# A change to a kernel

A Trainium2 kernel in Tile for eight cores. Each change is traced through the code before it is run; then its result is given, and at the end why.

## The inputs

From the reference program:

~~~python
kernel_name = 'mk_vit_tower_d1_tok_img1024_r4_315dd4'
~~~

The reference program's inputs, by name, type and shape, before any split over the cores:

~~~text
x: bfloat16 [32, 64, 64, 3]
L0_tok_weight: bfloat16 [256, 768]
L0_attn_Wq: bfloat16 [256, 1024]
L0_attn_Wk: bfloat16 [256, 1024]
L0_attn_Wv: bfloat16 [256, 1024]
L0_attn_Wo: bfloat16 [1024, 256]
L0_attn_bo: bfloat16 [256]
L0_ffn_gate_w: bfloat16 [256, 8]
L0_ffn_gate_b: bfloat16 [8]
L0_ffn_w1: bfloat16 [8, 256, 512]
L0_ffn_b1: bfloat16 [8, 512]
L0_ffn_w2: bfloat16 [8, 256, 512]
L0_ffn_b2: bfloat16 [8, 512]
L0_ffn_wg: bfloat16 [8, 512, 512]
L0_ffn_bg: bfloat16 [8, 512]
L0_ffn_w3: bfloat16 [8, 512, 256]
L0_ffn_b3: bfloat16 [8, 256]
~~~

## The kernel

This version passes the check below.

~~~python
from contextlib import ExitStack
import concourse.tile as tile
from concourse import mybir
BF = mybir.dt.bfloat16
F16 = mybir.dt.float16
F32 = mybir.dt.float32
F32R = mybir.dt.float32r
I32 = mybir.dt.int32
U32 = mybir.dt.uint32
ALU = mybir.AluOpType
ACTF = mybir.ActivationFunctionType
AX = mybir.AxisListType
GROUPS = [list(range(8))]
CORES = ("core_a", "core_b", "hbm")
SCALE = 1.0 / ((1.0 / 256**0.5) * 768**0.5)
EPS = 1e-5
BANK = 2048
def input_shard_spec():
    e = (CORES, None)
    return {
        "x": (CORES, None, None, None),
        "L0_ffn_w1": (CORES, None, None),
        "L0_ffn_b1": e,
        "L0_ffn_w2": (CORES, None, None),
        "L0_ffn_b2": e,
        "L0_ffn_wg": (CORES, None, None),
        "L0_ffn_bg": e,
        "L0_ffn_w3": (CORES, None, None),
    }
def kernel(tc: tile.TileContext, ins: dict, outs: list) -> None:
    nc = tc.nc
    out = outs[0]
    with (
        tc.sbuf_pool(name="sb", bufs=1) as sb,
        tc.psum_pool(name="ps", bufs=1) as ps,
        tc.manual_schedule(),
    ):
        def S(name, shape, dt=BF):
            return sb.tile(shape, dt, name=name)
        def P(name, bank, shape, dt=F32):
            return ps.tile(shape, dt, name=name, offset=bank * BANK)
        V, A, G, T = nc.vector, nc.scalar, nc.gpsimd, nc.tensor
        def load(name, key, rearr, shape, eng, **kw):
            t = S(name, shape)
            h = ins[key]
            src = h[tuple(slice(None) for _ in h.shape)]
            eng.dma_start(out=t[:], in_=src.rearrange(rearr, **kw))
            return t
        xt = S("xt", [64, 768])
        wn = S("wn", [128, 2, 768])
        nc.sync.dma_start(out=xt[:], in_=ins["x"][:, :, :, :].rearrange("b (s r) w h -> (b s) (r w h)", r=4))
        wsrc = ins["L0_tok_weight"][:, :].rearrange("(a p) d -> p a d", p=128)
        for n in range(3):
            nc.sync.dma_start(out=wn[:, :, 256 * n : 256 * n + 256], in_=wsrc[:, :, 256 * n : 256 * n + 256])
        wq = load("wq", "L0_attn_Wq", "(k p) n -> p k n", [128, 2, 1024], nc.sync, p=128)
        wk = load("wk", "L0_attn_Wk", "(k p) n -> p k n", [128, 2, 1024], nc.sync, p=128)
        brow = S("brow", [14, 128])
        nc.sync.dma_start(out=brow[12:14, :], in_=ins["L0_attn_bo"][:].rearrange("(f p) -> f p", p=128))
        for n, k in enumerate(("L0_ffn_b1", "L0_ffn_b2", "L0_ffn_bg")):
            nc.sync.dma_start(out=brow[4 * n : 4 * n + 4, :], in_=ins[k][:, :].rearrange("o (f p) -> (o f) p", p=128))
        wv = load("wv", "L0_attn_Wv", "(k p) n -> p k n", [128, 2, 1024], nc.sync, p=128)
        wo = load("wo", "L0_attn_Wo", "(k p) n -> p k n", [128, 8, 256], nc.sync, p=128)
        gw = load("gw", "L0_ffn_gate_w", "(k p) n -> p k n", [128, 2, 8], nc.sync, p=128)
        gbb = S("gbb", [64, 8])
        nc.sync.dma_start(out=gbb[:], in_=ins["L0_ffn_gate_b"][:].unsqueeze(0).broadcast_to([64, 8]))
        w2 = load("w2", "L0_ffn_w2", "o (k p) n -> p (o k) n", [128, 2, 512], nc.sync, p=128)
        w1 = load("w1", "L0_ffn_w1", "o (k p) n -> p (o k) n", [128, 2, 512], nc.sync, p=128)
        wg = load("wg", "L0_ffn_wg", "o (k p) n -> p (o k) n", [128, 4, 512], nc.sync, p=128)
        w3 = load("w3", "L0_ffn_w3", "o (k p) n -> p (o k) n", [128, 4, 256], nc.sync, p=128)
        zt = S("zt", [128, 512])
        for n in range(2):
            V.memset(zt[:, 256 * n : 256 * n + 256], 0.0)
        xq = S("xq", [128, 4, 320])
        for q in range(4):
            V.memset(xq[:, q], 0.0)
        scr = S("scr", [1, 2], F32)
        V.memset(scr[:], 0.0)
        epsb = S("epsb", [128, 1], F32)
        V.memset(epsb[:], EPS)
        A.preload_act_table_set("natural_log_exp_and_others")
        eps1 = S("eps1", [128, 1], F32)
        V.memset(eps1[:], EPS / SCALE**2)
        def warm(name, bank, *cols):
            d = P(name, bank, [128, 512])
            for n in cols:
                T.matmul(d[:, 0:n], zt[:, 0:128], zt[:, 0:n], start=True, stop=True)
        idf = S("idf", [128, 128], F32)
        idb = S("idb", [128, 128])
        G.memset(idf[:], 0.0)
        G.affine_select(out=idf[:], in_=idf[:], compare_op=ALU.not_equal, fill=1.0, base=0, pattern=[[-1, 128]], channel_multiplier=1)
        V.tensor_copy(idb[:], idf[:])
        half = S("half", [128, 1], F32)
        G.memset(half[:], -0.5)
        pidx = S("pidx", [128, 1], I32)
        G.iota(pidx[:], pattern=[[0, 1]], base=0, channel_multiplier=1)
        kio = S("kio", [128, 4, 16], F32)
        G.iota(kio[:], pattern=[[0, 4], [1, 16]], base=0, channel_multiplier=0, allow_small_or_imprecise_dtypes=True)
        eio = S("eio", [64, 8], F32)
        G.iota(eio[:], pattern=[[1, 8]], base=0, channel_multiplier=0, allow_small_or_imprecise_dtypes=True)
        qbd = S("qbd", [128, 8, 4, 2, 16], F32)
        G.memset(qbd[:], 0.0)
        qmask = S("qmask", [64, 16], F32)
        tmask = S("tmask", [128, 4, 2, 16])
        V.memset(tmask[:], 0.0)
        V.tensor_reduce(out=qmask[:], in_=idf[:64, :64].rearrange("p (t q) -> p q t", t=4), axis=AX.X, op=ALU.add)
        qi = S("qi", [128, 1], I32)
        V.tensor_scalar(out=qi[:], in0=pidx[:], scalar1=15, scalar2=None, op0=ALU.bitwise_and)
        qf = S("qf", [128, 1], F32)
        V.tensor_copy(qf[:], qi[:])
        mneg = S("mneg", [128, 4, 16])
        V.tensor_scalar(out=mneg[:], in0=kio[:], scalar1=qf[:], scalar2=-1e30, op0=ALU.is_gt, op1=ALU.mult)
        yP = S("yP", [128, 2, 64], F32)
        yrest = S("yrest", [128, 2, 64], F32)
        ysq = S("ysq", [128, 2, 64], F32)
        yps = S("yps", [128, 3, 2, 128])
        yss = S("yss", [128, 2, 2, 128])
        yr = S("yr", [128, 2, 128], F32R)
        gwx = S("gwx", [128, 2, 9])
        web = S("web", [128, 128])
        dmat = S("dmat", [128, 4, 128])
        weq = S("weq", [128, 8, 16])
        b3 = S("b3", [128, 256])
        for t in (yps[:], yss[:], yr[:].bitcast(F32), web[:], weq[:], b3[:], dmat[:]):
            G.memset(t, 0.0)
        G.memset(gwx[:, :, 8:9], 1.0 / 256)
        onesb = S("onesb", [128, 128])
        G.memset(onesb[:], 1.0 / 256)
        idr = S("idr", [128, 128], F32R)
        onesr = S("onesr", [128, 128], F32R)
        G.memset(onesr[:].bitcast(F32), 1.0 / 256)
        meanw = S("meanw", [128, 2], F32R)
        V.memset(meanw[:].bitcast(F32), 1.0 / 256)
        nc.sync.dma_start(out=b3[0:8], in_=ins["L0_ffn_b3"][:, :])
        warm("wm0", 3, *[256] * 10, *[32] * 8)
        for t in range(4):
            G.tensor_copy(tmask[:, t, int(t == 1), :], idf[:, 16 * t : 16 * t + 16])
        G.tensor_copy(idr[:], idf[:])
        nidb = S("nidb", [128, 128])
        G.tensor_scalar(out=nidb[:], in0=idf[:], scalar1=-1.0, scalar2=None, op0=ALU.mult)
        V.tensor_copy(
            xq[0:64, :, 64:256].rearrange("n q (r c) -> n q r c", r=4), xt[:].rearrange("n (r q c) -> n q r c", r=4, q=4)
        )
        px = [P(f"px{u}", 2 + 3 * u, [128, 3, 2, 16, 2]) for u in range(2)]
        even, odd = (idb[:, :64].rearrange("p (m d) -> p d m", d=2)[:, d, :] for d in range(2))
        xT = S("xT", [128, 7, 64])
        V.memset(xT[:, 6], 0.0)
        wT = S("wT", [128, 6, 256])
        wsh = S("wsh", [128, 6], F16)
        def wturn(c):
            pw = P(f"pw{c}", (0, 1, 6, 7, 0, 1)[c], [128, 256], BF)
            for a in range(2):
                T.transpose(pw[:, a * 128 : a * 128 + 128], wn[:, a, c * 128 : c * 128 + 128], idb[:])
            with nc.allow_low_precision(reason="the sum is rounded once, at the end"):
                if c not in (1, 4):
                    V.tensor_scalar(out=wT[:, c], in0=pw[:], scalar1=1.0, scalar2=0.0, op0=ALU.mult, op1=ALU.add, accum_out=wsh[:, c : c + 1])
                else:
                    A.activation(wT[:, c], pw[:], ACTF.Copy, accum_out=wsh[:, c : c + 1])
        for t, lo, sel in ((0, 64, even), (2, 128, odd)):
            for q in range(4):
                T.matmul(px[q // 2][:, t, q % 2], xq[:, q, lo : lo + 128], sel, start=True, stop=True)
        for q in range(4):
            for n, (lo, sel) in enumerate(((192, even), (0, odd))):
                T.matmul(px[q // 2][:, 1, q % 2], xq[:, q, lo : lo + 128], sel, start=n == 0, stop=n == 1)
        xTn = S("xTn", [128, 6, 64])
        def half_of(t, u, g):
            return t[:, 0:6].rearrange("p (g c) (n q) -> p g c q n", g=2, q=4)[:, g, :, 2 * u : 2 * u + 2]
        for u in range(2):
            for g in range(2):
                (A.copy, V.tensor_copy)[u](half_of(xT, u, g), px[u][:, :, :, :, g])
        def xneg(u):
            for g in range(2):
                A.mul(half_of(xTn, u, g), px[u][:, :, :, :, g], -1.0 / 256)
        xneg(0)
        for c in range(6):
            wturn(c)
            if c == 1:
                xneg(1)
        pxT = P("pxT", 3, [128, 2, 64])
        def xmm(c):
            for k in range(2):
                T.matmul(
                    pxT[:, k], wT[:, c, k * 128 : k * 128 + 128], xT[:, c], start=c + k == 0, stop=c == 5, skip_group_check=True
                )
        def mean(c):
            T.matmul(
                pxT[:], wsh[:, c : c + 1].broadcast_to([128, 128]), xTn[:, c].unsqueeze(1).broadcast_to([128, 2, 64]),
                start=False, stop=c == 5, skip_group_check=True,
            )
        for c in range(4):
            xmm(c)
        for c in range(4):
            mean(c)
        for c in range(4, 6):
            xmm(c)
            mean(c)
        every = [S(f"every{k}", [128, 8, 64]) for k in range(2)]
        yin = S("yin", [128, 4, 256])
        fin = S("fin", [64, 8, 256])
        aparts = ((0, 0, 32), (0, 32, 64), (1, 0, 64))
        parts = ((0, 2, 0, 32), (2, 3, 32, 16), (3, 4, 48, 16))
        yparts = [yin[:, a:b] for a, b, _, _ in parts]
        fparts = [fin[p : p + n] for _, _, p, n in parts]
        stack = ExitStack()
        cc = stack.enter_context(
            tc.collective(replica_groups=GROUPS, shared_outs=[*(every[k][:, :, a:b] for k, a, b in aparts), *yparts, *fparts], sems=8)
        )
        s_ag, s_a2a, s_fin = cc.sems[0:3], cc.sems[3:6], (cc.sems[6], cc.sems[7], cc.sems[7])
        x2 = S("x2", [128, 2, 4, 2, 16])
        xc1 = S("xc1", [128, 2, 64], F32)
        x2v = x2[:].rearrange("p k i d q -> p (k i) d q")
        x4 = xc1[:].rearrange("p k (i q) -> p (k i) q", i=4)
        V.tensor_copy(x2[:, :, :, 0, :], pxT[:].rearrange("p k (i q) -> p k i q", i=4))
        V.tensor_copy(xc1[:], pxT[:])
        xsq = S("xsq", [128, 2, 4, 2, 16], F32R)
        A.activation(xsq[:].rearrange("p k i d q -> p (k i) d q"), x4.unsqueeze(2).broadcast_to([128, 8, 2, 16]), ACTF.Square)
        V.tensor_tensor(out=x2v[:, :, 1, :], in0=x4, in1=x2v[:, :, 0, :], op=ALU.subtract)
        xhd = S("xhd", [128, 2, 4, 2, 16])
        for d in range(2):
            G.tensor_copy(xhd[:, :, :, d, :], x2[:, :, :, 0, :])
        kT = S("kT", [128, 8, 64], F32)
        lnv = S("lnv", [128, 65], F32)
        rsa = S("rsa", [128, 66], F32)
        rsb, rsv = rsa[:, 0:64], rsa[:, 64:66]
        def project(w, p, c0, c1, parts=(0, 1)):
            for n in parts:
                for c in range(c0, c1):
                    for k in range(2):
                        T.matmul(
                            p[:, c - c0], w[:, k, c * 128 : c * 128 + 128], x2[:, k, :, n, :],
                            start=n + k + c - c0 == 0, stop=n + k == 2, skip_group_check=True,
                        )
        pq = [P(f"pq{u}", 6 + u, [128, 4, 4, 16]) for u in range(2)]
        project(wq, pq[0], 0, 4, (0,))
        project(wq, pq[1], 4, 8, (0,))
        project(wq, pq[0], 0, 4, (1,))
        pvar = P("pvar", 5, [128, 66])
        for k in range(2):
            T.matmul(
                pvar[:, 0:64].rearrange("p (i q) -> p i q", i=4), onesr[:], xsq[:, k, :, 0, :],
                start=k == 0, stop=k == 1, skip_group_check=True,
            )
        def qcopy(u, copy):
            for j in range(2):
                copy(qbd[64 * j : 64 * j + 64, 4 * u : 4 * u + 4, :, j, :], pq[u][64 * j : 64 * j + 64])
        def rstd(a, b):
            A.activation(lnv[:, a:b], pvar[:, a:b], ACTF.Ln, bias=eps1[:])
            A.activation(rsa[:, a:b], lnv[:, a:b], ACTF.Exp, scale=-0.5)
        qcopy(0, V.tensor_copy)
        rstd(0, 64)
        project(wq, pq[1], 4, 8, (1,))
        qcopy(1, A.copy)
        pk = [P(f"pk{u}", u, [128, 4, 64]) for u in range(2)]
        def kscale(u):
            V.tensor_tensor(out=kT[:, 4 * u : 4 * u + 4], in0=pk[u][:], in1=rsb.unsqueeze(1).broadcast_to([128, 4, 64]), op=ALU.mult)
        project(wk, pk[0], 0, 4)
        kscale(0)
        pscs = [P(f"psc{u}", 2 + u, [128, 4, 16]) for u in range(2)]
        for u in range(2):
            T.matmul(pscs[u][:], idb[:], mneg[:], start=True, stop=True)
        project(wk, pk[1], 4, 8)
        kscale(1)
        for k in range(2):
            T.matmul(
                pvar[:, 64:66], xsq[:, k].rearrange("p i d q -> p (i d q)"), meanw[:],
                start=False, stop=k == 1, skip_group_check=True,
            )
        rstd(64, 65)
        G.tensor_scalar(out=rsv[:, 1:2], in0=rsv[:, 0:1], scalar1=0.125, scalar2=None, op0=ALU.mult)
        def scores(u):
            for c in range(4):
                for i in range(4):
                    T.matmul(
                        pscs[u][32 * i : 32 * i + 32, c, :], qbd[:, 4 * u + c, i], kT[:, 4 * u + c, 16 * i : 16 * i + 16],
                        start=False, stop=True, skip_group_check=True, tile_position=(0, 32 * i),
                    )
        pvs = []
        vh = S("vh", [128, 2, 4, 128], F16)
        vl = S("vl", [128, 2, 4, 128], F16)
        def vmm2(n, a, b, bank):
            p = P(f"pvd{n}{a}", bank, [128, b - a, 128])
            for k in range(2):
                T.matmul(
                    p[:], xhd[:, k].rearrange("p i d q -> p (i d q)"),
                    wv[:, k, n * 512 + 128 * a : n * 512 + 128 * b], start=k == 0, stop=k == 1,
                )
            return p
        def vlow(p, a, b):
            V.scalar_tensor_tensor(
                out=vl[:, 0, a:b], in0=p[:], scalar=rsv[:, 0:1], in1=vh[:, 0, a:b], op0=ALU.mult, op1=ALU.subtract
            )
        def vmm(n):
            pv = P(f"pv{n}", 5 - n, [128, 4, 128])
            for k in range(2):
                T.matmul(pv[:], x2[:, k], wv[:, k, n * 512 : n * 512 + 512], start=k == 0, stop=k == 1)
            pvs.append(pv)
        def two(t):
            return t.unsqueeze(2).broadcast_to([128, 4, 2, 16])
        sm_ = []
        for u in range(2):
            d = {n: S(f"{n}{u}", [128, 4], F32) for n in ("mx", "sm", "ri")}
            d.update({n: S(f"{n}{u}", [128, 4, 16], F32) for n in ("sc", "ex", "pr")})
            d["phl"] = S(f"phl{u}", [128, 4, 2, 16], F16)
            d["ph16"], d["pl16"] = (d["phl"][:, :, n] for n in range(2))
            d.update({n: S(f"{n}{u}", [128, 4, 32], F16) for n in ("pTh", "pTl")})
            sm_.append(d)
        def bc(t):
            return t[:].unsqueeze(2).broadcast_to([128, 4, 16])
        def s_max(u):
            V.tensor_reduce(out=sm_[u]["mx"][:], in_=pscs[u][:], axis=AX.X, op=ALU.max)
        def s_sub(u):
            V.tensor_tensor(out=sm_[u]["sc"][:], in0=pscs[u][:], in1=bc(sm_[u]["mx"]), op=ALU.subtract)
            A.activation(sm_[u]["ex"][:], sm_[u]["sc"][:], ACTF.Exp, scale=rsv[:, 1:2])
        def s_sum(u):
            V.tensor_reduce(out=sm_[u]["sm"][:], in_=sm_[u]["ex"][:], axis=AX.X, op=ALU.add)
        def s_rec(u):
            V.reciprocal(sm_[u]["ri"][:], sm_[u]["sm"][:])
        def s_mul(u):
            V.tensor_tensor(out=sm_[u]["ph16"], in0=sm_[u]["ex"][:], in1=bc(sm_[u]["ri"]), op=ALU.mult)
            G.tensor_tensor(out=sm_[u]["pr"][:], in0=sm_[u]["ex"][:], in1=bc(sm_[u]["ri"]), op=ALU.mult)
            G.tensor_tensor(out=sm_[u]["pl16"], in0=sm_[u]["pr"][:], in1=sm_[u]["ph16"], op=ALU.subtract)
        def s_turn(u, a, b):
            V.transpose(sm_[u][b][:], a)
        scores(0)
        scores(1)
        pb = P("pb", 6, [128, 14], BF)
        T.transpose(pb[:], brow[:], idb[:14, :14])
        vmm(0)
        vmm(1)
        pvd1 = vmm2(1, 0, 4, 6)
        pvd0 = vmm2(0, 0, 2, 7)
        s_max(0)
        s_sub(0)
        bcol = S("bcol", [128, 14], F32)
        A.copy(bcol[:], pb[:])
        mbs = S("mbs", [128, 64], F32)
        hTc = S("hTc", [128, 2, 64], F32)
        for k in range(2):
            G.tensor_scalar(
                out=hTc[:, k], in0=xc1[:, k], scalar1=SCALE, scalar2=bcol[:, 12 + k : 13 + k], op0=ALU.mult, op1=ALU.add
            )
        s_max(1)
        s_sub(1)
        s_sum(0)
        s_rec(0)
        s_sum(1)
        s_mul(0)
        s_rec(1)
        s_mul(1)
        s_turn(0, two(sm_[0]["ph16"]), "pTh")
        s_turn(1, two(sm_[1]["ph16"]), "pTh")
        for n in range(2):
            A.mul(vh[:, n], pvs[n][:], rsv[:, 0:1])
        v32 = S("v32", [128, 4, 128], F32)
        A.mul(v32[:], pvd1[:], rsv[:, 0:1])
        G.tensor_tensor(out=vl[:, 1], in0=v32[:], in1=vh[:, 1], op=ALU.subtract)
        poT = P("poT", 7, [128, 2, 64])
        pa = [P("pa0", 0, [128, 2, 32, 16]), P("pa1", 2, [128, 2, 32, 16])]
        def pvmm(vx, name, first, chunks):
            for c in chunks:
                for j in range(2):
                    for i in range(4):
                        T.matmul(
                            pa[i // 2][64 * j : 64 * j + 64, i % 2, c, :],
                            vx[32 * i : 32 * i + 32, c // 4, c % 4, 64 * j : 64 * j + 64],
                            sm_[c // 4][name][32 * i : 32 * i + 32, c % 4, 16 * j : 16 * j + 16],
                            start=first and c == chunks[0], stop=True, skip_group_check=True, tile_position=(32 * i, 64 * j),
                        )
        ah = S("ah", [128, 8, 4, 16], F16)
        al = S("al", [128, 8, 4, 16], F16)
        HALVES = (4, 0)
        CS = (4, 5, 6, 7, 0, 1, 2, 3)
        def apart(u, c, n=4):
            src = pa[u][:, :, c : c + n]
            return src, *(t[:, c : c + n, 2 * u : 2 * u + 2].rearrange("p c i q -> p i c q") for t in (ah, al))
        def lowpart(u, c, n):
            src, hi, lo = apart(u, c, n)
            V.tensor_tensor(out=lo, in0=src, in1=hi, op=ALU.subtract)
        pvmm(vh, "pTh", True, range(8))
        vlow(pvd0, 0, 2)
        pvd0 = vmm2(0, 2, 4, 5)
        for c in HALVES:
            src, hi, lo = apart(0, c)
            A.copy(hi, src)
            src, hi, lo = apart(1, c)
            V.tensor_copy(hi, src)
        def wout(a, first, chunks):
            for n, c in enumerate(chunks):
                for k in range(2):
                    T.matmul(
                        poT[:, k], wo[:, c, 128 * k : 128 * k + 128], a[:, c],
                        start=first and n + k == 0, stop=n == 7, skip_group_check=True,
                    )
        wout(ah, True, CS)
        A.preload_act_table_set("abs_reciprocal_sqrt_and_small")
        vlow(pvd0, 2, 4)
        yA = S("yA", [128, 2, 64], F32)
        yb = S("yb", [128, 2, 64])
        sqA = S("sqA", [128, 2, 64])
        xcA = S("xcA", [128, 2, 64], F32)
        m2 = S("m2", [128, 64], F16)
        rs2 = S("rs2", [128, 64], F32)
        mine = [S(f"mine{k}", [128, 64]) for k in range(2)]
        pmean = P("pmean", 5, [128, 64])
        pmsq = P("pmsq", 4, [128, 64])
        pcg = P("pcg", 5, [128, 8])
        warm("wm6", 6, 512, 512)
        s_turn(1, sm_[1]["phl"][:].rearrange("p c d q -> p c (d q)"), "pTl")
        V.tensor_tensor(out=yb[:], in0=poT[:], in1=hTc[:], op=ALU.add)
        V.tensor_tensor(out=sqA[:], in0=yb[:], in1=yb[:], op=ALU.mult)
        s_turn(0, sm_[0]["phl"][:].rearrange("p c d q -> p c (d q)"), "pTl")
        V.tensor_tensor(out=yA[:], in0=poT[:], in1=hTc[:], op=ALU.add)
        for k in range(2):
            T.matmul(pmean[:], onesb[:], yb[:, k], start=k == 0, stop=k == 1)
        pvmm(vl, "pTl", False, CS[:4])
        for k in range(2):
            T.matmul(pmsq[:], onesb[:], sqA[:, k], start=k == 0, stop=False)
        A.activation(m2[:], pmean[:], ACTF.Square)
        T.matmul(pmsq[:], nidb[:], m2[:], start=False, stop=True)
        V.tensor_tensor(out=xcA[:], in0=yA[:], in1=pmean[:].unsqueeze(1).broadcast_to([128, 2, 64]), op=ALU.subtract)
        A.activation(rs2[:], pmsq[:], ACTF.Abs_reciprocal_sqrt, bias=epsb[:])
        pvmm(vl, "pTl", False, CS[4:])
        lowpart(0, 0, 4)
        for k in range(2):
            V.tensor_tensor(out=mine[k][:], in0=xcA[:, k], in1=rs2[:], op=ALU.mult)
        agi = [
            cc.remote_dma_broadcast_einops(every[k][:, :, a:b], mine[k][:, a:b], remote_sem=s_ag[n], repeat="R p t -> S p R t")
            for n, (k, a, b) in enumerate(aparts)
        ]
        pmb = P("pmb", 5, [128, 64])
        for c in range(6):
            T.matmul(pmb[:], wsh[:, c : c + 1].broadcast_to([128, 128]), xT[:, c], start=c == 0, stop=c == 5)
        warm("wm8", 6, 512, 512)
        af = S("af", [128, 2, 4, 16], F32)
        src, hi, lo = apart(0, 4)
        A.copy(af[:], src)
        A.mul(mbs[:], pmb[:], SCALE / 256)
        G.tensor_tensor(out=lo, in0=af[:], in1=hi, op=ALU.subtract)
        lowpart(1, 0, 4)
        lowpart(1, 4, 4)
        A.activation(scr[:, 1:2], scr[:, 0:1], ACTF.Silu)
        wout(al, False, range(8))
        for k in range(2):
            T.matmul(pcg[:], onesb[:], gw[:, k], start=k == 0, stop=k == 1)
        V.tensor_tensor(out=yP[:], in0=poT[:], in1=hTc[:], op=ALU.add)
        ncg = S("ncg", [64, 8], F32)
        G.tensor_copy(gwx[:, :, 0:8], gw[:])
        V.tensor_scalar(out=ncg[:], in0=pcg[0:64], scalar1=-256.0, scalar2=None, op0=ALU.mult)
        A.copy(yps[:, 0, :, 0:64], yP[:])
        A.activation(ysq[:], yP[:], ACTF.Square)
        A.copy(yss[:, 0, :, 0:64], ysq[:])
        V.tensor_tensor(out=yrest[:], in0=yP[:], in1=yps[:, 0, :, 0:64], op=ALU.subtract)
        V.tensor_copy(yps[:, 1, :, 0:64], yrest[:])
        V.tensor_tensor(out=yps[:, 2, :, 0:64], in0=yrest[:], in1=yps[:, 1, :, 0:64], op=ALU.subtract)
        V.tensor_tensor(out=yss[:, 1, :, 0:64], in0=ysq[:], in1=yss[:, 0, :, 0:64], op=ALU.subtract)
        G.tensor_tensor(
            out=yr[:, :, 0:64], in0=yP[:], in1=mbs[:].unsqueeze(1).broadcast_to([128, 2, 64]), op=ALU.add
        )
        z = S("z", [128, 4, 512])
        x2s = S("x2s", [128, 4, 512])
        def first_mm(f, k):
            if k == 0:
                p12[f] = P(f"p2_{f}", (6, 4, 2, 6)[f], [128, 512]), P(f"p1_{f}", (0, 1, 3, 0)[f], [128, 512])
            for p, w in zip(p12[f], (w2, w1)):
                T.matmul(p[:], w[:, k, f * 128 : f * 128 + 128], every[k][:], start=k == 0, stop=k == 1)
        def first_ev(f):
            p2, p1 = p12[f]
            A.activation(x2s[:, f], p2[:], ACTF.Identity, bias=bcol[:, 4 + f : 5 + f])
            V.scalar_tensor_tensor(out=z[:, f], in0=p1[:], scalar=bcol[:, f : f + 1], in1=x2s[:, f], op0=ALU.add, op1=ALU.mult)
        p12 = {}
        def first(f):
            if f == 0:
                p12[f] = P("p2_0", 6, [128, 512]), P("p1_0", 0, [128, 512])
                for n, (k, a, b) in enumerate(aparts):
                    cc.wait_inc(s_ag[n], agi[n], acquire=[every[k][:, :, a:b]])
                    for p, w in zip(p12[f], (w2, w1)):
                        T.matmul(
                            p[:].rearrange("p (r t) -> p r t", r=8)[:, :, a:b], w[:, k, 0:128], every[k][:, :, a:b],
                            start=n == 0, stop=k == 1, skip_group_check=True,
                        )
            else:
                for k in range(2):
                    first_mm(f, k)
            first_ev(f)
        for f in range(3):
            first(f)
        pg = P("pg", 5, [128, 10])
        for n in range(3):
            for k in range(2):
                T.matmul(pg[:, 0:9], yps[:, n, k], gwx[:, k], start=n + k == 0, stop=n + k == 3)
        pgq = P("pgq", 7, [128, 2])
        for n in range(2):
            for k in range(2):
                T.matmul(pgq[:], yss[:, n, k], onesb[:, 0:2], start=n + k == 0, stop=n + k == 2)
        lg = S("lg", [64, 8], F32)
        raw = S("raw", [64, 9], F32)
        ve3 = S("ve3", [64, 1], F32)
        rs3 = S("rs3", [64, 1], F32)
        V.tensor_copy(raw[:], pg[0:64, 0:9])
        V.scalar_tensor_tensor(out=ve3[:], in0=raw[:, 8:9], scalar=raw[:, 8:9], in1=pgq[0:64, 0:1], op0=ALU.mult, op1=ALU.subtract)
        V.tensor_scalar(out=ve3[:], in0=ve3[:], scalar1=-1.0, scalar2=EPS, op0=ALU.mult, op1=ALU.add)
        G.tensor_tensor(out=rs3[:], in0=ve3[:], in1=half[0:64], op=ALU.pow)
        first(3)
        s = S("s", [128, 4, 4, 8, 16])
        pgs = [P(f"pg{g}", (2, 3, 5, 7)[g], [128, 512]) for g in range(4)]
        def gmm(g, f):
            T.matmul(pgs[g][:], wg[:, f, g * 128 : g * 128 + 128], z[:, f], start=f == 0, stop=f == 3)
        for g in range(4):
            gmm(g, 0)
        for g in range(4):
            for f in range(1, 4):
                gmm(g, f)
        V.scalar_tensor_tensor(out=raw[:, 0:8], in0=ncg[:], scalar=raw[:, 8:9], in1=raw[:, 0:8], op0=ALU.mult, op1=ALU.add)
        V.scalar_tensor_tensor(out=lg[:], in0=raw[:, 0:8], scalar=rs3[:], in1=gbb[:], op0=ALU.mult, op1=ALU.add)
        m8 = S("m8", [64, 8], F32)
        V.max(m8[:], lg[:])
        i8 = S("i8", [64, 8], U32)
        V.max_index(i8[:], m8[:], lg[:])
        i8f = S("i8f", [64, 2], F32)
        V.tensor_copy(i8f[:], i8[:, 0:2])
        dm = S("dm", [64, 1], F32)
        V.tensor_tensor(out=dm[:], in0=m8[:, 0:1], in1=m8[:, 1:2], op=ALU.subtract)
        th = S("th", [64, 1], F32)
        def silu(g, lo, hi):
            A.activation(
                s[:, g, lo:hi].rearrange("p t r q -> p r t q"),
                pgs[g][:].rearrange("p (r t q) -> p r t q", r=8, t=4)[:, :, lo:hi],
                ACTF.Silu, bias=bcol[:, 8 + g : 9 + g],
            )
        silu(0, 0, 4)
        A.activation(th[:], dm[:], ACTF.Tanh, scale=0.5)
        silu(1, 0, 4)
        silu(2, 0, 4)
        silu(3, 0, 2)
        silu(3, 2, 4)
        pp = S("pp", [64, 2], F32)
        V.tensor_scalar(out=pp[:, 0:1], in0=th[:], scalar1=0.5, scalar2=0.5, op0=ALU.mult, op1=ALU.add)
        V.tensor_scalar(out=pp[:, 1:2], in0=th[:], scalar1=-0.5, scalar2=0.5, op0=ALU.mult, op1=ALU.add)
        we = S("we", [64, 8], F32)
        we2 = S("we2", [64, 8], F32)
        V.tensor_scalar(out=we[:], in0=eio[:], scalar1=i8f[:, 0:1], scalar2=pp[:, 0:1], op0=ALU.is_equal, op1=ALU.mult)
        V.tensor_scalar(out=we2[:], in0=eio[:], scalar1=i8f[:, 1:2], scalar2=pp[:, 1:2], op0=ALU.is_equal, op1=ALU.mult)
        V.tensor_tensor(out=we[:], in0=we[:], in1=we2[:], op=ALU.add)
        V.tensor_copy(web[0:64, 0:8], we[:])
        V.tensor_tensor(
            out=weq[0:64], in0=we[:].unsqueeze(2).broadcast_to([64, 8, 16]),
            in1=qmask[:].unsqueeze(1).broadcast_to([64, 8, 16]), op=ALU.mult,
        )
        pys = [P(f"py{t}", (4, 0, 1, 6)[t], [128, 256]) for t in range(4)]
        ysend = S("ysend", [128, 4, 256])
        def down(g, t):
            T.matmul(pys[t][:], s[:, g, t], w3[:, g], start=g == 0, stop=g == 3)
        weT = S("weT", [128, 128])
        pwe = P("pwe", 2, [128, 128])
        pD = P("pD", 3, [128, 4, 32])
        incs = []
        def send(u):
            a, b = parts[u][0:2]
            incs.append(cc.remote_dma_broadcast_einops(
                yin[:, a:b], ysend[:, a:b], remote_sem=s_a2a[u], rearrange="R (S q) t h -> S (R q) t h", sizes={"q": 16},
            ))
        for g in range(2):
            for t in range(2):
                down(g, t)
        T.matmul(pwe[:], web[:], idb[:], start=True, stop=True)
        T.matmul(pD[:], weq[:].rearrange("p r q -> p (r q)"), tmask[:], start=True, stop=True)
        V.tensor_copy(weT[:], pwe[:])
        V.tensor_copy(dmat[:, 0:2, 0:32], pD[:, 0:2])
        V.tensor_copy(dmat[:, 2, 32:48], pD[:, 2, 0:16])
        V.tensor_copy(dmat[:, 3, 48:64], pD[:, 3, 0:16])
        for g in range(2, 4):
            for t in range(2):
                down(g, t)
        V.tensor_copy(ysend[:, 0], pys[0][:])
        A.copy(ysend[:, 1], pys[1][:])
        send(0)
        for g in range(4):
            down(g, 2)
        V.tensor_copy(ysend[:, 2], pys[2][:])
        send(1)
        py3 = [pys[3], P("py3b", 5, [128, 64])]
        for e, (a, b) in enumerate(((0, 192), (192, 256))):
            for g in range(4):
                T.matmul(py3[e][:, 0 : b - a], s[:, g, 3], w3[:, g, a:b], start=g == 0, stop=g == 3)
            (V.tensor_copy, A.copy)[e](ysend[:, 3, a:b], py3[e][:, 0 : b - a])
        send(2)
        om = [S(f"om{u}", [64, 256]) for u in range(3)]
        def rest(p, lo, hi):
            T.matmul(p[:], weT[:], b3[:, lo:hi], start=True, stop=True)
            for k in range(lo // 128, hi // 128):
                T.matmul(
                    p[:, 128 * k - lo : 128 * k - lo + 128], yr[:, k], idr[:], start=False, stop=True, skip_group_check=True
                )
        pres = P("pres", 7, [128, 256])
        rest(pres, 0, 256)
        res = S("res", [64, 256], F32)
        A.copy(res[:], pres[0:64])
        accs = (
            ((P("pc0a", 3, [128, 128]), 0, 128), (P("pc0b", 2, [128, 128]), 128, 256)),
            ((P("pc1", 1, [128, 256]), 0, 256),),
            ((P("pc2a", 0, [128, 128]), 0, 128), (P("pc2b", 4, [128, 128]), 128, 256)),
        )
        for u in (0, 2):
            rest(*accs[u][1])
        def combine(u):
            a, b, p0, n = parts[u]
            cc.wait_inc(s_a2a[u], incs[u], acquire=[yparts[u]])
            lead = slice(p0 // 32 * 32, p0 + n)
            for m, (p, lo, hi) in enumerate(accs[u]):
                for t in range(a, b):
                    T.matmul(
                        p[:], dmat[:, t], yin[:, t, lo:hi], start=m == 0 and t == a, stop=t == b - 1, skip_group_check=True
                    )
                if m == 0:
                    V.tensor_tensor(out=om[u][lead, lo:hi], in0=p[lead], in1=res[lead, lo:hi], op=ALU.add)
                else:
                    A.copy(om[u][lead, lo:hi], p[lead])
            incs.append(
                cc.remote_dma_broadcast_einops(fparts[u], om[u][p0 : p0 + n], remote_sem=s_fin[u], repeat="R p h -> S p R h")
            )
        for u in range(3):
            combine(u)
        cc.wait_inc(s_fin[0], incs[3], acquire=[fparts[0]])
        cc.wait_inc(s_fin[1], incs[4] + incs[5], acquire=fparts[1:])
        stack.close()
        dst = out[:, :, :].rearrange("(r b) n h -> (b n) r h", r=8)
        nc.sync.dma_start(out=dst[0:32], in_=fin[0:32])
        nc.sync.dma_start(out=dst[32:64], in_=fin[32:64])
~~~

## The check

Each version is built for the chip and then run in the instruction-level simulator with its race detector on. The run must end, and the outputs must be finite and agree with the reference within bounds. A version can fail by a data race, a semaphore race, a deadlock, NaN or inf, wrong values, a read of memory that it has not written, or a refusal by the build. The simulator fills memory that was never written with NaN and refuses most reads of bytes that still belong to an earlier tile. Tile gives a tile its slot at its first write; tiles of one tag take their slots in the order in which the code first writes them, while other ready work may be reordered; a deadlock over slots is found when the kernel is built. The race detector takes semaphore waits and drains, with what follows from them, as order. Queue order serves between TensorE's matmuls and transposes, except in the row-tile case below; on another engine it does not order a compute instruction's write after an earlier compute instruction's read, whatever the distance. It also counts as data races, when nothing orders them, two engines on one PSUM bank and 32-partition quadrant, reads included; two matmuls from different row tiles of one tiling mode into one bank and quadrant; and two Pool instructions in which different Q7 cores both read or both write the same 16 partitions, the cores being counted from each operand's start partition. A wait on an engine's compute instruction covers its earlier compute instructions. Most reads of SBUF or PSUM bytes last written under another tensor's name are refused, padding included.

## Change 1, to the kernel above

~~~diff
--- before.py
+++ after.py
@@ -351,75 +351,74 @@
         for n in range(2):
             A.mul(vh[:, n], pvs[n][:], rsv[:, 0:1])
         v32 = S("v32", [128, 4, 128], F32)
-        A.mul(v32[:], pvd1[:], rsv[:, 0:1])
-        G.tensor_tensor(out=vl[:, 1], in0=v32[:], in1=vh[:, 1], op=ALU.subtract)
-        poT = P("poT", 7, [128, 2, 64])
-        pa = [P("pa0", 0, [128, 2, 32, 16]), P("pa1", 2, [128, 2, 32, 16])]
-        def pvmm(vx, name, first, chunks):
-            for c in chunks:
+        def vlow1(a, b):
+            A.mul(v32[:, a:b], pvd1[:, a:b], rsv[:, 0:1])
+            G.tensor_tensor(out=vl[:, 1, a:b], in0=v32[:, a:b], in1=vh[:, 1, a:b], op=ALU.subtract)
+        def s_turn_low(u):
+            s_turn(u, sm_[u]["phl"][:].rearrange("p c d q -> p c (d q)"), "pTl")
+        poT = P("poT", 4, [128, 2, 64])
+        pa = [[P(f"pa{u}{h}", 2 * u + h, [128, 2, 4, 16]) for h in range(2)] for u in range(2)]
+        def pvmm(vx, name, first, h):
+            for c in range(4):
                 for j in range(2):
                     for i in range(4):
                         T.matmul(
-                            pa[i // 2][64 * j : 64 * j + 64, i % 2, c, :],
-                            vx[32 * i : 32 * i + 32, c // 4, c % 4, 64 * j : 64 * j + 64],
-                            sm_[c // 4][name][32 * i : 32 * i + 32, c % 4, 16 * j : 16 * j + 16],
-                            start=first and c == chunks[0], stop=True, skip_group_check=True, tile_position=(32 * i, 64 * j),
+                            pa[i // 2][h][64 * j : 64 * j + 64, i % 2, c, :],
+                            vx[32 * i : 32 * i + 32, h, c, 64 * j : 64 * j + 64],
+                            sm_[h][name][32 * i : 32 * i + 32, c, 16 * j : 16 * j + 16],
+                            start=first and c + i % 2 == 0, stop=True, skip_group_check=True, tile_position=(32 * i, 64 * j),
                         )
         ah = S("ah", [128, 8, 4, 16], F16)
         al = S("al", [128, 8, 4, 16], F16)
-        HALVES = (4, 0)
-        CS = (4, 5, 6, 7, 0, 1, 2, 3)
-        def apart(u, c, n=4):
-            src = pa[u][:, :, c : c + n]
-            return src, *(t[:, c : c + n, 2 * u : 2 * u + 2].rearrange("p c i q -> p i c q") for t in (ah, al))
-        def lowpart(u, c, n):
-            src, hi, lo = apart(u, c, n)
+        def apart(u, h):
+            hi, lo = (t[:, 4 * h : 4 * h + 4, 2 * u : 2 * u + 2].rearrange("p c i q -> p i c q") for t in (ah, al))
+            return pa[u][h][:], hi, lo
+        def lowpart(u, h):
+            src, hi, lo = apart(u, h)
             V.tensor_tensor(out=lo, in0=src, in1=hi, op=ALU.subtract)
-        pvmm(vh, "pTh", True, range(8))
+        vlow1(0, 2)
+        s_turn_low(0)
+        for h in range(2):
+            pvmm(vh, "pTh", True, h)
+            for u, copy in ((0, A.copy), (1, V.tensor_copy)):
+                src, hi, lo = apart(u, h)
+                copy(hi, src)
+        vlow1(2, 4)
+        A.preload_act_table_set("abs_reciprocal_sqrt_and_small")
+        s_turn_low(1)
         vlow(pvd0, 0, 2)
         pvd0 = vmm2(0, 2, 4, 5)
-        for c in HALVES:
-            src, hi, lo = apart(0, c)
-            A.copy(hi, src)
-            src, hi, lo = apart(1, c)
-            V.tensor_copy(hi, src)
-        def wout(a, first, chunks):
-            for n, c in enumerate(chunks):
+        def wout(a, first):
+            for c in range(8):
                 for k in range(2):
                     T.matmul(
                         poT[:, k], wo[:, c, 128 * k : 128 * k + 128], a[:, c],
-                        start=first and n + k == 0, stop=n == 7, skip_group_check=True,
+                        start=first and c + k == 0, stop=c == 7, skip_group_check=True,
                     )
-        wout(ah, True, CS)
-        A.preload_act_table_set("abs_reciprocal_sqrt_and_small")
-        vlow(pvd0, 2, 4)
-        yA = S("yA", [128, 2, 64], F32)
+        wout(ah, True)
         yb = S("yb", [128, 2, 64])
         sqA = S("sqA", [128, 2, 64])
         xcA = S("xcA", [128, 2, 64], F32)
         m2 = S("m2", [128, 64], F16)
         rs2 = S("rs2", [128, 64], F32)
         mine = [S(f"mine{k}", [128, 64]) for k in range(2)]
-        pmean = P("pmean", 5, [128, 64])
-        pmsq = P("pmsq", 4, [128, 64])
+        pmean = P("pmean", 6, [128, 64])
+        pmsq = P("pmsq", 7, [128, 64])
         pcg = P("pcg", 5, [128, 8])
         warm("wm6", 6, 512, 512)
-        s_turn(1, sm_[1]["phl"][:].rearrange("p c d q -> p c (d q)"), "pTl")
         V.tensor_tensor(out=yb[:], in0=poT[:], in1=hTc[:], op=ALU.add)
         V.tensor_tensor(out=sqA[:], in0=yb[:], in1=yb[:], op=ALU.mult)
-        s_turn(0, sm_[0]["phl"][:].rearrange("p c d q -> p c (d q)"), "pTl")
-        V.tensor_tensor(out=yA[:], in0=poT[:], in1=hTc[:], op=ALU.add)
         for k in range(2):
             T.matmul(pmean[:], onesb[:], yb[:, k], start=k == 0, stop=k == 1)
-        pvmm(vl, "pTl", False, CS[:4])
         for k in range(2):
             T.matmul(pmsq[:], onesb[:], sqA[:, k], start=k == 0, stop=False)
-        A.activation(m2[:], pmean[:], ACTF.Square)
+        V.tensor_scalar(out=m2[:], in0=pmean[:], scalar1=0.0, scalar2=2.0, op0=ALU.abs_max, op1=ALU.pow)
         T.matmul(pmsq[:], nidb[:], m2[:], start=False, stop=True)
-        V.tensor_tensor(out=xcA[:], in0=yA[:], in1=pmean[:].unsqueeze(1).broadcast_to([128, 2, 64]), op=ALU.subtract)
+        pvmm(vl, "pTl", False, 1)
+        V.tensor_tensor(out=xcA[:], in0=yb[:], in1=pmean[:].unsqueeze(1).broadcast_to([128, 2, 64]), op=ALU.subtract)
+        vlow(pvd0, 2, 4)
         A.activation(rs2[:], pmsq[:], ACTF.Abs_reciprocal_sqrt, bias=epsb[:])
-        pvmm(vl, "pTl", False, CS[4:])
-        lowpart(0, 0, 4)
+        pvmm(vl, "pTl", False, 0)
         for k in range(2):
             V.tensor_tensor(out=mine[k][:], in0=xcA[:, k], in1=rs2[:], op=ALU.mult)
         agi = [
@@ -431,14 +430,15 @@
             T.matmul(pmb[:], wsh[:, c : c + 1].broadcast_to([128, 128]), xT[:, c], start=c == 0, stop=c == 5)
         warm("wm8", 6, 512, 512)
         af = S("af", [128, 2, 4, 16], F32)
-        src, hi, lo = apart(0, 4)
+        src, hi, lo = apart(0, 1)
         A.copy(af[:], src)
         A.mul(mbs[:], pmb[:], SCALE / 256)
         G.tensor_tensor(out=lo, in0=af[:], in1=hi, op=ALU.subtract)
-        lowpart(1, 0, 4)
-        lowpart(1, 4, 4)
+        lowpart(1, 1)
+        lowpart(1, 0)
+        lowpart(0, 0)
         A.activation(scr[:, 1:2], scr[:, 0:1], ACTF.Silu)
-        wout(al, False, range(8))
+        wout(al, False)
         for k in range(2):
             T.matmul(pcg[:], onesb[:], gw[:, k], start=k == 0, stop=k == 1)
         V.tensor_tensor(out=yP[:], in0=poT[:], in1=hTc[:], op=ALU.add)
@@ -459,7 +459,7 @@
         x2s = S("x2s", [128, 4, 512])
         def first_mm(f, k):
             if k == 0:
-                p12[f] = P(f"p2_{f}", (6, 4, 2, 6)[f], [128, 512]), P(f"p1_{f}", (0, 1, 3, 0)[f], [128, 512])
+                p12[f] = P(f"p2_{f}", (6, 7, 2, 6)[f], [128, 512]), P(f"p1_{f}", (0, 1, 3, 0)[f], [128, 512])
             for p, w in zip(p12[f], (w2, w1)):
                 T.matmul(p[:], w[:, k, f * 128 : f * 128 + 128], every[k][:], start=k == 0, stop=k == 1)
         def first_ev(f):
@@ -487,7 +487,7 @@
         for n in range(3):
             for k in range(2):
                 T.matmul(pg[:, 0:9], yps[:, n, k], gwx[:, k], start=n + k == 0, stop=n + k == 3)
-        pgq = P("pgq", 7, [128, 2])
+        pgq = P("pgq", 4, [128, 2])
         for n in range(2):
             for k in range(2):
                 T.matmul(pgq[:], yss[:, n, k], onesb[:, 0:2], start=n + k == 0, stop=n + k == 2)
~~~

### Trace

1. Hunks in order.
   - Hunk 1a: the full-width `A.mul(v32...)` and its `G.tensor_tensor` become `vlow1(a, b)`, called for (0,2) and (2,4). `s_turn_low` wraps the phl transpose.
   - Hunk 1b: `poT` moves from bank 7 to bank 4. `pa` goes from two tiles of [128,2,32,16] F32 to four of [128,2,4,16] at bank `2 * u + h`.
   - Hunk 1c: `pvmm` takes `h`, indexes `pa[i // 2][h][..., i % 2, c, :]`, and starts on `c + i % 2 == 0`.
   - Hunk 1d: `apart`, `lowpart` and `wout` are re-indexed, and the high copies run per h. The table preload, the transposes and `vlow` calls move.
   - Hunk 1e: `yA` goes and `xcA` reads `yb`. `pmean` moves from bank 5 to 6, `pmsq` from 4 to 7. `m2` moves from ScalarE to a VectorE `abs_max`/`pow`.
   - Hunk 2: `apart(0, 1)` feeds `af`; three `lowpart` calls follow; `wout(al, False)`.
   - Hunks 3 and 4: `p2_1` moves from bank 4 to 7, `pgq` from 7 to 4.

2. `vlow1`. Does every element of `vl[:, 1]` get written before `pvmm(vl, "pTl", False, 1)`? Slices 0:2 and 2:4 cover the four chunks. `v32[:, a:b]` is written by ScalarE from `pvd1[:, a:b]` just before GpSimd reads it, and `vh[:, 1]` was written by the preceding `A.mul` loop. GpSimd touches only SBUF. This closes.

3. `s_turn_low(0)` and `s_turn_low(1)`. Both read `phl`, whose halves `ph16` and `pl16` were written in `s_mul(u)` earlier, by VectorE and GpSimd. Both `pTl` tiles are filled before the low `pvmm` calls. This closes.

4. `pa` geometry. The old tile held 2·32·16·4 = 4096 bytes per partition, two banks, with `i % 2` striding 32·16·4 = 2048 bytes. So pa0 put i = 0 in bank 0 and i = 1 in bank 1; pa1 put i = 2 in bank 2 and i = 3 in bank 3. Each row tile had a bank of its own.
   The new tile holds 2·4·16·4 = 512 bytes, inside one bank, with `i % 2` striding 4·16·4 = 256 bytes. pa00 is bank 0, pa01 bank 1, pa10 bank 2, pa11 bank 3. For h = 0, i = 0 and i = 1 both write bank 0, and i = 2 and i = 3 both write bank 2.

5. Question: do those pairs meet as different row tiles? The call carries `tile_position=(32 * i, 64 * j)`, with K = 32 rows and M = 64 columns. First trip h = 0, c = 0, j = 0:
   - i = 0: row tile 0, output `pa[0][0][0:64, 0, 0, :]`, bank 0, partitions 0–63, bytes 0–63.
   - i = 1: row tile 32, output `pa[0][0][0:64, 1, 0, :]`, bank 0, partitions 0–63, bytes 256–319.
   - i = 2 and i = 3: row tiles 64 and 96, bank 2, partitions 0–63.
   
   Middle trip c = 2, j = 1: i = 0 and 1 write bank 0, partitions 64–127, at bytes 128 and 384. Last trip h = 1, c = 3, j = 1: i = 2 and 3 write bank 3, partitions 64–127. Every trip sends adjacent matmuls of one tiling mode, from different row tiles, into one bank and the same two quadrants.

6. Does anything order i = 0 before i = 1? Both are on the TensorE queue, and no other engine's result stands between them: their operands `vh`/`vl` and `pTh`/`pTl` were ready for the whole h. The columns are disjoint, but the Trainium skill's PSUM page states that different row tiles cannot access one bank at the same time, that software must synchronize them, and that such writes into one bank × quadrant raise a collision at 4 or more fp32 columns; here there are 16. The tensor engine page states that matmuls on different row groups run concurrently, a few ns apart. Tile gives two TensorE instructions queue order only, which does not serve across row tiles. The check names exactly this pair as a data race. The suspicion is followed to a failure: the first pair is reached in `pvmm(vh, "pTh", True, 0)`.

7. Start flags. For c = 0, i = 0 the start clears the bits of bank 0 on partitions 64j to 64j+63. Then i = 1 with no start overwrites, since its bits are clear. Later c values do likewise at their own columns. In the low pass all bits are set and sums accumulate. This arithmetic is sound if the queue order held; it also relies on i = 0's clear preceding i = 1's write, which is the unordered pair.

8. Could the build stop first on a slot cycle? Bank by bank:
   - Bank 0: pk0 (last read `kscale(0)`), pa00, then p1_0 after `lowpart(0, 0)`.
   - Bank 1: pk1, pa01, then p1_1 after the `af` copy.
   - Banks 2 and 3: psc0 and psc1 (last read `s_sub`), pa10 and pa11, then p2_2 and p1_2 after `lowpart(1, 0)` and `lowpart(1, 1)`.
   - Bank 4: pv1 (read by `A.mul(vh[:, 1])`), poT until `yP`, pgq until `ve3`, then py0.
   - Bank 5: pv0, pvd02 until `vlow(pvd0, 2, 4)`, pmb, pcg, pg.
   - Bank 6: pvd10 until `vlow1(2, 4)`, wm6, pmean until `xcA`, wm8, p2_0.
   - Bank 7: pvd00 until `vlow(pvd0, 0, 2)`, pmsq until `rs2`, p2_1, then pg3.
   
   The one to follow is wm6, which waits for `vlow1(2, 4)` on ScalarE. That stands behind `A.copy(hi, src)` for h = 1, which needs `pvmm` h = 1, issued earlier on TensorE. No cycle. pmb waits for `vlow(pvd0, 2, 4)`, behind `xcA`, which needs `yb` and pmean. No cycle.

9. VectorE `m2`: `in0=pmean[:]` is one PSUM input, the output is F16 in SBUF, and |mean| raised to 2.0 equals its square. `ALU.pow` already appears on GpSimd as a tensor_tensor op; the Trainium skill does not say whether VectorE takes it as a scalar stage. Nothing printed shows a refusal.

10. `xcA` from `yb`: `yA` has no other reader in the printed lines. `yb` is bf16 and `mine` is bf16 as well, so the extra rounding is of the size of one already present, in the expert input only; the gate path still uses fp32 `yP`. This is unlikely to decide the check.

11. High copies and low parts. While ScalarE reads pa00 (bank 0) and VectorE pa10 (bank 2), TensorE may write banks 1 and 3 for h = 1: no shared bank. The `al` quarters are (u=0,h=1) by GpSimd, and (1,1), (1,0), (0,0) by VectorE: all four are written before `wout(al, False)`.

12. Weighing. The placement of two row tiles in each `pa` bank is certain on every schedule, at the first `pvmm`, and repeats in all four calls. The `pow` operand and the bf16 centering are only possible concerns, and no slot cycle was found. The forecast is a data race: a PSUM bank conflict between matmuls of row tiles 0 and 32 in bank 0, with 64 and 96 alike in bank 2.

Verdict before the run: it fails with a data race (chance of passing: 4 in 100).

### Result

The version failed with a data race.

~~~text
concourse.bass_interp.WorkerRaceCondition: Worker process crashed during simulation: 1 (exit code 1), 2 (exit code 1), 3 (exit code 1), 4 (exit code 1), 5 (exit code 1), 6 (exit code 1), 7 (exit code 1), 8 (exit code 1)
Worker 1 raised bass_rust.PsumBankConflict: PSUM bank conflict (core 0): PE WRITE(pa00_505) and the earlier PE WRITE(pa00_505) both use PSUM bank 0, partitions 0-31, and nothing orders them: the earlier instruction is PE instruction #316 and engine PE is only synchronized with PE instructions through #302. PSUM collision: two Tensor Engine matmuls from different row tiles (stationary operands at SBUF partitions 0 and 32, tiling mode 32x64) write the same PSUM bank quadrant (partitions 0-63 and 0-63) without ordering. The PE array runs different row tiles of one tiling mode concurrently; on trn [cut]
Prior Instruction I-514 :  PE Matmult wait:S[DVE_88]>=42 out=[dt.float32@pa00_505_set:[[128, 64], [1, 16]]] in=[dt.float16@pTh0_420_set:[[128, 32], [1, 16]], dt.float16@vh_411_set:[[1024, 32], [1, 64]]] start_tensor_calc=True stop_tensor_calc=True tile_size=(32, 64) tile_position=(0, 0) ldweights=False  layer=timed_kernel
Current Instruction I-515 :  PE Matmult out=[dt.float32@pa00_505_set+64:[[128, 64], [1, 16]]] in=[dt.float16@pTh0_420_set+4096:[[128, 32], [1, 16]], dt.float16@vh_411_set+32768:[[1024, 32], [1, 64]]] start_tensor_calc=False stop_tensor_calc=True tile_size=(32, 64) tile_position=(32, 0) ldweights=False  layer=timed_kernel
Prior Instruction Traceback:
File "kernel.py", line 382, in kernel
pvmm(vh, "pTh", True, h)
File "kernel.py", line 365, in pvmm
T.matmul(
Current Instruction Traceback:
File 
~~~

## Trying a fix

Steps 5 and 6 already found this fault: I-514 and I-515 are i = 0 and i = 1 of the first `pvmm`, row tiles 0 and 32, both in `pa00`, bank 0. Each row tile needs its own bank again, with h only selecting columns.

~~~diff
--- before.py
+++ after.py
@@ -358,5 +358,5 @@
             s_turn(u, sm_[u]["phl"][:].rearrange("p c d q -> p c (d q)"), "pTl")
         poT = P("poT", 4, [128, 2, 64])
-        pa = [[P(f"pa{u}{h}", 2 * u + h, [128, 2, 4, 16]) for h in range(2)] for u in range(2)]
+        pa = [P(f"pa{u}", 2 * u, [128, 2, 32, 16]) for u in range(2)]
         def pvmm(vx, name, first, h):
             for c in range(4):
@@ -364,8 +364,8 @@
                     for i in range(4):
                         T.matmul(
-                            pa[i // 2][h][64 * j : 64 * j + 64, i % 2, c, :],
+                            pa[i // 2][64 * j : 64 * j + 64, i % 2, 4 * h + c, :],
                             vx[32 * i : 32 * i + 32, h, c, 64 * j : 64 * j + 64],
                             sm_[h][name][32 * i : 32 * i + 32, c, 16 * j : 16 * j + 16],
-                            start=first and c + i % 2 == 0, stop=True, skip_group_check=True, tile_position=(32 * i, 64 * j),
+                            start=first and h + c == 0, stop=True, skip_group_check=True, tile_position=(32 * i, 64 * j),
                         )
         ah = S("ah", [128, 8, 4, 16], F16)
@@ -373,5 +373,5 @@
         def apart(u, h):
             hi, lo = (t[:, 4 * h : 4 * h + 4, 2 * u : 2 * u + 2].rearrange("p c i q -> p i c q") for t in (ah, al))
-            return pa[u][h][:], hi, lo
+            return pa[u][:, :, 4 * h : 4 * h + 4], hi, lo
         def lowpart(u, h):
             src, hi, lo = apart(u, h)
~~~

The stride of 2048 bytes puts row tile i alone in bank i, in both passes. Only h = 0, c = 0 clears bits, so the h = 1 pass keeps the sums of h = 0. The h = 1 matmuls now wait for the h = 0 copies, which wait for nothing later, so no cycle arises. Banks 0 to 3 stay the total. The remaining risks are the untried VectorE `pow` and the bf16 centering, both hidden so far. Chance of passing: 82 in 100.

The patched version stopped with an error in the simulator.

~~~text
concourse.bass_interp.WorkerFailure: Worker process crashed during simulation: 1 (exit code 1), 2 (exit code 1), 3 (exit code 1), 4 (exit code 1), 5 (exit code 1), 6 (exit code 1), 7 (exit code 1), 8 (exit code 1)
Worker 1 raised NotImplementedError: DVE TensorScalarPtr wait:S[PE_88]>=261 out=[dt.float16@m2_607_set:[[64, 128], [1, 64]]] in=[dt.float32@pmean_611_set:[[64, 128], [1, 64]], 0, 2] op0=AluOpType.abs_max reverse0=False op1=AluOpType.pow reverse1=False apply_transpose=False is_tensor_scalar_addr=False is_scalar_tensor_tensor=False is_tensor_tensor_scan=False negate_second_output=False  update:S[DVE_88]++1 layer=timed_kernel: abs_max, pow has no VectorE implementation on trn2 (neuron-cc rejects it); use GpSimd
(The other workers' errors are in this exception's `raised`, and on stderr.)
~~~

### A second try, on top of the first

The first try's cause held: worker 1 now gets past all high `pvmm` calls and `wout(ah, True)` to `m2`, so the bank conflict there is gone and a second fault that it hid shows. The message says that the VectorE instruction writing `m2_607` from `pmean_611`, with `abs_max` then `pow` and scalars 0 and 2, has no VectorE implementation on trn2. Change 1 brought that line in for a ScalarE `Square`. The message's advice, GpSimd, fails here: `pmean` is in PSUM, which GpSimd cannot access. A VectorE `tensor_tensor` of `pmean` with itself would take two PSUM inputs, the second read as zeros. The repair must square one PSUM input into F16. ScalarE's `Square` does so, as the passing kernel did under the same table set, so only this line goes back. No other printed VectorE line uses `pow`.

~~~diff
--- before.py
+++ after.py
@@ -413,5 +413,5 @@
         for k in range(2):
             T.matmul(pmsq[:], onesb[:], sqA[:, k], start=k == 0, stop=False)
-        V.tensor_scalar(out=m2[:], in0=pmean[:], scalar1=0.0, scalar2=2.0, op0=ALU.abs_max, op1=ALU.pow)
+        A.activation(m2[:], pmean[:], ACTF.Square)
         T.matmul(pmsq[:], nidb[:], m2[:], start=False, stop=True)
         pvmm(vl, "pTl", False, 1)
~~~

ScalarE reads `pmean` after the table preload and before `rs2`, as in the passing kernel, and nothing that it waits for depends on a later ScalarE instruction. `xcA` on VectorE reads the same bank 6, and Tile orders the two within one tensor. No space is added. What remains unseen is the rest of the low pass, the new places in banks 4, 6 and 7, and the bf16 centering of `xcA` against the bounds. Chance of passing: 86 in 100.

The patched version passed the check.

The runs confirm both faults; the patched version was not run on a chip. The patch cures them. It gives up the four separate `pa` tiles, so the h = 1 matmuls wait for the h = 0 high copies, and `m2` on VectorE. "The repair must square one PSUM input" is too strong: a VectorE copy of `pmean` to SBUF, then a multiply with itself, was open. No other printed place needs mending.

## Why change 1 failed

The deciding rule is on the Trainium skill's PSUM page: different row tiles of one tiling mode may not write one bank and quadrant unordered, and queue order does not serve there. Before the change, `i % 2` stepped 2048 bytes, so each of the four row tiles had a bank of its own.

The second fault had another rule: that GpSimd takes `pow` in a `tensor_tensor`, as in the `rs3` line, does not show that VectorE has it in a `tensor_scalar`, and the message says that VectorE has no implementation of the pair `abs_max`, `pow` on trn2. The ScalarE `Square` needed neither.

A chip is harmed by the first fault: the page measured error 1004 from 4 fp32 columns per matmul upward; here each writes 16.

The trace in hindsight. The forecast was right. Steps 4 to 6 decided it and hold, and step 6 also named the first pair that the message reports.

Step 8's search for a slot cycle holds for the failing version, since its run reached the simulator, and its moves in banks 4, 6 and 7 are in the patched version, which passed.

Step 9's open question about `pow` was a real fault, hidden behind the first: the simulator refused the line once the run reached it, and its message says that neuron-cc rejects it too. Its arithmetic, that |mean| raised to 2.0 is the square, was right but did not bear on support. Step 10's judgement held: the patched version keeps the bf16 centering of `xcA` and stays within the bounds.

Step 11 found no shared bank between the h = 0 copies and the h = 1 matmuls. That held for the four tiles, but the patched version gives it up: there both halves use all four banks.

To carry over. When a PSUM tile written by several row tiles is made smaller, recompute the byte stride of the index that separates the row tiles: below 2048 bytes it no longer gives each row tile its own bank. That is a fault where the row tiles are of one tiling mode and also write one quadrant, and nothing but queue order stands between them. When an operation moves to another engine, check that the engine has it in that form: its use elsewhere in the kernel on a different engine proves nothing.
